# A change to a kernel

A Trainium2 kernel in raw Bass. Each change is traced through the code before it is run; then its result is given, and at the end why.

## The inputs

From the reference program:

~~~python
kernel_name = 'mk_adaln_d1_jaxref_r8_700f6c'
~~~

The reference program's inputs, by name, type and shape:

~~~text
L0_attn_hidden_states: float32 [4, 1024, 128]
L0_attn_Wqkv: float32 [384, 128]
L0_attn_bqkv: float32 [384]
L0_attn_Wd: float32 [128, 128]
L0_attn_bd: float32 [128]
L0_ffn_Wq: float32 [512, 128]
L0_ffn_keys: float32 [4, 128, 2, 64]
L0_ffn_down_embed: float32 [2048, 128]
L0_ffn_up_embed: float32 [2048, 128]
L0_ffn_Wg: float32 [512, 128]
L0_ffn_Wu: float32 [512, 128]
L0_ffn_Wd: float32 [128, 512]
L0_c: float32 [4, 128]
L0_wmod: float32 [128, 768]
~~~

## The kernel

This version passes the check below. Parts that the changes do not touch are left out, as marked.

~~~python
import concourse.bass as bass
from concourse import mybir
from contextlib import ExitStack
F32 = mybir.dt.float32
BF16 = mybir.dt.bfloat16
U32 = mybir.dt.uint32
ALU = mybir.AluOpType
ACT = mybir.ActivationFunctionType
AX = mybir.AxisListType
B, S, D = 4, 1024, 128
P = 128
NI = S // P
H, HD = 16, 8
G2 = H // 2
SCALE = HD ** -0.5
EPS = 1e-5
INTER, RH, NKEY, NEXP, TOPK = 512, 4, 128, 2048, 8
HALF = 64
NB = 32
NC = P // NB
KR = 48
SLOTS = RH * TOPK + 1
BIG = -1.0e30
C_ID, C_MASK, C_BONES = 0, P, 2 * P
C_COS = C_BONES + H
C_SIN = C_COS + S
C_EYE = C_SIN + S
C_DZ = C_EYE + NB * NB
C_IOTA = C_DZ + HD + 1
C_ALL = C_IOTA + TOPK
# ... lines 31 to 36 left out
    hh, d, g2 = row // 64, row // 8 % 8, row % 8
# ... lines 38 to 46 left out
def adaln_block(nc, x, wqkv, bqkv, wd, bd, wq, keys, down, up, wg, wu, wd2, cc, wmod, cst_in, out, STOP=3, dbg=None):
    ctx = ExitStack()
    with ctx:
        def sb(name, shape, dt=F32, at=ctx):
            return at.enter_context(nc.sbuf_tensor(name, shape, dt))
        def sem(name):
            return ctx.enter_context(nc.semaphore(name))
        def dram(name, shape, dt):
            return nc.dram_tensor(name, shape, dt, kind="Internal").ap()
        qs_d = dram("qs_d", [B, 2, KR, G2, S], BF16)
        ks_d = dram("ks_d", [B, 2, KR, G2, S], BF16)
        ed_d = dram("ed_d", [B, P, 2, G2, P], F32)
        rd_d = dram("rd_d", [B * H, P], F32)
        z_d = dram("z_d", [P, 2, NB, NB], F32)
        table = dram("table", [NEXP, 2 * D], F32)
        cst = sb("cst", [P, C_ALL])
        xs = sb("xs", [P, B, NI, D])
        mod = sb("mod", [P, B, 6, D])
# ... lines 65 to 68 left out
        ident = cst[:, C_ID:C_ID + P]
        pb = [ctx.enter_context(nc.psum_tensor(f"pb{i}", [P, 1024], F32)) for i in range(4)]
        names = ("w_in", "tab_in", "c_ready", "wt_ps", "wt_sb", "silu_c", "scb", "mod_ps", "mod_sb", "setup_dve", "pool_c",
                 "bias_ps",
                 "h_ready", "hT_ps", "hT_sb", "var_ready", "sd_ready", "proj", "rope", "parts", "parts_st", "prod_ready",
                 "ld_ps", "ld_sb", "v_ps", "v_sb",
                 "m_ld", "e_ld", "e_done", "rT_sb", "rn_ps", "max_lg", "max_red", "mx_ready", "mT_done", "qm_ready", "e_lg", "exp_done",
                 "av_done", "ed_masked", "ast_ready", "ast2_ready", "r_done", "r_evac", "ed_st", "a_ready",
                 "rd_ready", "rdT_ps", "rdT_sb", "rd_st", "x_ld", "es_ready", "z_ready", "z_st",
                 "vt_ld", "rr_ready", "px_done", "acur", "acc_done",
                 "ac_ready", "at_ps", "at_sb", "y_ps", "h2_ready", "var2", "sd2", "h2T_ps", "h2T_sb", "gu_ps", "sg", "act",
                 "mlp_ps", "q_ps", "q_sb", "sim_ps", "sim_red", "sub_ready", "ex_ready", "idx_ready", "gathered",
                 "dots", "silu_w", "g_free", "out_ready", "out_st", "act_own", "dve", "pool_own", "passed_dve", "passed_pe", "passed_pool")
        s = {n: sem(n) for n in names}
        def link(eng, ins, own, count):
            count[0] += 1
            ins.then_inc(own, 1)
            eng.wait_ge(own, count[0])
        def wait_alone(eng, what, value, passed):
            eng.wait_ge(s[what], value)
            eng.sem_inc(s[passed], 1)
        att = ExitStack()
        v_all = sb("v_all", [P, B, NI, H, HD], at=att)
        ldg = sb("ldg", [P, B, NI, H], at=att)
        km = sb("km", [P, G2, S], BF16, at=att)
        ke = sb("ke", [P, G2, S], BF16, at=att)
        qa = sb("qa", [P, G2, P], BF16, at=att)
        mx = sb("mx", [P, G2, P], BF16, at=att)
        identb = sb("identb", [P, P], BF16, at=att)
        maskb = sb("maskb", [P, P], BF16, at=att)
        prep = ExitStack()
        wnat = sb("wnat", [P, 24, D], at=prep)
        wrow = sb("wrow", [1, 3 * D], at=prep)
# ... lines 102 to 107 left out
        wm = sb("wm", [P, 6 * D], at=prep)
# ... lines 109 to 122 left out
        qm = sb("qm", [P, G2, P], BF16, at=att)
        mraw = sb("mraw", [P, H, 2], at=att)
        mfin = sb("mfin", [P, H], at=att)
        esub = sb("esub", [P, B, H], at=att)
        es = sb("es", [P, B, H], at=att)
        et = sb("et", [P, 2, 8, P], at=att)
        ed = sb("ed", [P, 2, G2, P], at=att)
        ast = sb("ast", [P, NI - 1, H, HD + 1], at=att)
        rsb = sb("rsb", [P, B, H, HD + 1], at=att)
        rdn = sb("rdn", [P, B, H], at=att)
        rn = sb("rn", [P, B, H, HD], at=att)
        rdT = sb("rdT", [B * H, P], at=att)
        xb = sb("xb", [P, 2, NB, NB], at=att)
        rdb = sb("rdb", [P, 2, NB], at=att)
        zb = sb("zb", [P, 2, NB, NB], at=att)
        tb = sb("tb", [P, 2, NB, NB], at=att)
        edb = sb("edb", [P, 2, 2, G2, P], at=att)
        vtb = sb("vtb", [P, 2, H, NB], at=att)
        rts = sb("rts", [P, 4, P], at=att)
        rr = sb("rr", [P, 2, H, HD], at=att)
        acur = sb("acur", [P, 2, H, HD], at=att)
        att.close()
        ffn = ctx
# ... lines 146 to 182 left out
        def chunks_before(i):
            return 4 * sum(2 * (j + 1) for j in range(i))
        def chunk(i, b, n):
            return chunks_before(i) + b * (2 * (i + 1)) + n
        def mcount(i):
            return H * (1 if i < 4 else 2)
        def mlg(i, b, n):
            return 4 * sum(mcount(j) for j in range(i)) + b * mcount(i) + n
        def off(i, b, n):
            return 4 * sum(2 * j for j in range(i)) + b * (2 * i) + n
        def blocks(i, n):
            res = []
            for k in range(4):
                for hh in range(2):
                    g2, j = (4 * n + k, i) if n < 2 else (4 * (n % 2) + k, (n - 2) // 2)
                    res.append((hh * 4 + k, g2, hh, j))
            return res
# ... lines 200 to 202 left out
        pacc = [t.rearrange("p (h d) -> p h d", h=H) for t in (pb[1][:, 512:640], pb[2][:, 0:128])]
        block = ctx.enter_context(nc.Block())
        NSETUP_IN = [0]
        @block.sync
        def _(sp):
            w = s["w_in"]
            def ld(dst, src):
                sp.dma_start(dst, src).then_inc(w, 16)
                NSETUP_IN[0] += 1
            ld(cst[:, :], cst_in)
# ... lines 213 to 230 left out
            with sp.Fori(0, B) as b:
                for qk, dst, order in ((0, qs_d, (0, 0, 1, 1, 0, 2)), (1, ks_d, (0, 1, 0, 1, 2, 0))):
                    sp.wait_ge(s["parts"], 2 * b + qk + 1)
                    for hh in range(2):
                        for r, part in enumerate(order):
                            sp.dma_start(dst[b, hh, r * HD:(r + 1) * HD, :, :].rearrange("d g s -> (d g) s"),
                                         qkp[64 * hh:64 * hh + 64, qk, part, :]).then_inc(s["parts_st"], 16)
            sp.wait_ge(s["parts_st"], 16 * 24 * B)
            if STOP < 2:
                return
            sp.wait_ge(s["pool_c"], 1)
            sp.sem_inc(s["ed_st"], 16)
            def load_max(i, b):
                for hh in range(2):
                    sp.dma_start(km[64 * hh:64 * hh + KR, :, 0:(i + 1) * P], ks_d[b, hh, :, :, 0:(i + 1) * P]).then_inc(s["m_ld"], 16)
                    sp.dma_start(qa[64 * hh:64 * hh + KR, :, :], qs_d[b, hh, :, :, i * P:(i + 1) * P]).then_inc(s["m_ld"], 16)
            def load_exp(i, b):
                for hh in range(2):
                    sp.dma_start(ke[64 * hh:64 * hh + KR, :, 0:(i + 1) * P], ks_d[b, hh, :, :, 0:(i + 1) * P]).then_inc(s["e_ld"], 16)
            def attend_dma(i, b, after):
                step = 4 * i + b
                sp.wait_ge(s["qm_ready"], step + 1)
                if after:
                    load_max(*after)
                sp.wait_ge(s["ed_masked"], step + 1)
                sp.dma_start(ed_d[b], ed[:, :, :, :]).then_inc(s["ed_st"], 16)
                sp.wait_ge(s["e_done"], step + 1)
                if after:
                    load_exp(*after)
            load_max(0, 0)
            load_exp(0, 0)
            for i in range(NI):
                with sp.Fori(0, B - 1) as b:
                    attend_dma(i, b, (i, b + 1))
                attend_dma(i, B - 1, (i + 1, 0) if i < NI - 1 else None)
                sp.wait_ge(s["ed_st"], 64 * (i + 1) + 16)
                sp.wait_ge(s["z_st"], 16 * i) if i else None
                for b in range(B):
                    for c in range(NC):
                        for hh in range(2):
                            sp.dma_start(xb[b * 32 + c * 8:b * 32 + c * 8 + 8, hh, :, :],
                                         ed_d[b, c * NB:(c + 1) * NB, hh, :, c * NB:(c + 1) * NB].rearrange("j g i -> g j i")
                                         ).then_inc(s["x_ld"], 16)
                sp.wait_ge(s["rdT_sb"], i + 1)
                sp.dma_start(rd_d, rdT[:, :]).then_inc(s["rd_st"], 16)
                sp.wait_ge(s["rd_st"], 16 * (i + 1))
                rv = rd_d.rearrange("(b g e) n -> b e g n", b=B, e=2)
                for b in range(B):
                    for c in range(NC):
                        for hh in range(2):
                            sp.dma_start(rdb[b * 32 + c * 8:b * 32 + c * 8 + 8, hh, :], rv[b, hh, :, c * NB:(c + 1) * NB]).then_inc(s["x_ld"], 16)
                sp.wait_ge(s["z_ready"], i + 1)
                sp.dma_start(z_d, zb[:, :, :, :]).then_inc(s["z_st"], 16)
                sp.wait_ge(s["z_st"], 16 * (i + 1))
                zv = z_d.rearrange("(b c g) e k i -> b c e k g i", b=B, c=NC)
                with sp.Fori(0, B // 2) as pair:
                    sp.wait_ge(s["a_ready"], 4 * i + 2 * pair + 1)
                    for m in range(2):
                        b = 2 * pair + m
                        sp.dma_start(edb[:, m, :, :, :], ed_d[b]).then_inc(s["vt_ld"], 16)
                        vv = vtb[:, m, :, :].rearrange("p (g e) i -> p e g i", e=2)
                        for c in range(NC):
                            for hh in range(2):
                                sp.dma_start(vv[c * NB:(c + 1) * NB, hh, :, :], zv[b, c, hh, :, :, :]).then_inc(s["vt_ld"], 16)
            if STOP < 3:
                return
            sp.wait_ge(s["tab_in"], 32)
            sp.wait_ge(s["pool_c"], 2)
            sp.dma_start(gbuf[:, SLOTS - 1, :], table[NEXP - 1:NEXP, :].broadcast_to([P, 2 * D])).then_inc(s["tab_in"], 16)
            with sp.Fori(0, NI) as i:
# ... lines 301 to 303 left out
            sp.wait_ge(s["out_st"], 16 * B * NI)
        @block.gpsimd
        def _(g):
            nc.gpsimd.memset(ones1[:, :], 1.0).then_inc(s["c_ready"], 1)
            nc.gpsimd.memset(km[:, :, :], 1.0).then_inc(s["c_ready"], 1)
            nc.gpsimd.memset(ke[:, :, :], 1.0).then_inc(s["c_ready"], 1)
            nc.gpsimd.memset(qa[:, :, :], 0.0).then_inc(s["c_ready"], 1)
            nc.gpsimd.memset(mx[:, :, :], 0.0).then_inc(s["c_ready"], 1)
            nc.gpsimd.memset(a_all[:, :, :, :, :], 1.0).then_inc(s["c_ready"], 1)
            g.wait_ge(s["c_ready"], 6)
            g.sem_inc(s["pool_c"], 1)
            zero = g.to_reg(0.0)
            last_gathered = g.to_reg(NEXP - 2)
            if STOP < 2:
                return
            for i in range(NI):
                half = (i + 1) // 2
                with g.Fori(0, B) as b:
                    step = 4 * i + b
                    if i:
                        g.wait_ge(s["a_ready"], 4 * i + 1)
                        g.wait_ge(s["av_done"], off(i, b, 0) - 2 * (i - half) + 2)
                        nc.gpsimd.tensor_copy(ast[:, 0:half, :, :], a_all[:, b, 0:half, :, :]).then_inc(s["ast_ready"], 1)
                        if i > half:
                            wait_alone(g, "r_done", step, "passed_pool")
                            nc.gpsimd.tensor_copy(ast[:, half:i, :, :], a_all[:, b, half:i, :, :]).then_inc(s["ast2_ready"], 1)
                    wait_alone(g, "exp_done", chunk(i, b, 1) + 1 + 2, "passed_pool")
                    nc.gpsimd.affine_select(out=ed[:, :, :, :], in_=ed[:, :, :, :], compare_op=ALU.is_ge, fill=zero, base=0,
                                            pattern=[[0, 2], [0, G2], [1, P]], channel_multiplier=-1).then_inc(s["ed_masked"], 1)
            if STOP < 3:
                return
            g.wait_ge(s["a_ready"], 4 * NI + 1)
            nc.gpsimd.memset(gbuf[:, :, :], 0.0).then_inc(s["pool_own"], 1)
            g.wait_ge(s["pool_own"], 1)
            g.sem_inc(s["pool_c"], 1)
            g.wait_ge(s["tab_in"], 48)
            with g.Fori(0, NI) as i:
                g.wait_ge(s["at_ps"], i + 1)
                nc.gpsimd.tensor_copy(ac[:, :, :, :], a_all[:, :, i, :, 0:HD]).then_inc(s["ac_ready"], 1)
                wait_alone(g, "idx_ready", i + 1, "passed_pool")
                for t in range(B):
# ... lines 345 to 350 left out
        def _(a):
# ... lines 352 to 367 left out
            a.sem_inc(s["exp_done"], 2)
            def exps(i, b):
                step = 4 * i + b
                for n in range(2 * (i + 1)):
                    a.wait_ge(s["e_lg"], chunk(i, b, n) + 1)
                    src = pb[1 + n % 2][:, :].rearrange("p (e k i) -> p e k i", e=2, k=4)
                    if n < 2:
                        if n == 0:
                            a.wait_ge(s["ed_st"], 16 * (step + 1))
                        dst = ed[:, :, 4 * n:4 * n + 4, :]
                    else:
                        a.wait_ge(s["av_done"], off(i, b, n - 2) + 1)
                        dst = et[:, n % 2, :, :].rearrange("p (e k) i -> p e k i", e=2)
                    nc.scalar.activation(dst, src, ACT.Exp, scale=SCALE).then_inc(s["exp_done"], 1)
                a.wait_ge(s["r_done"], step + 1)
                nc.scalar.activation(rts[:, :, :].rearrange("p g n -> p (g n)"), pb[3][:, 0:512], ACT.Copy).then_inc(s["rT_sb"], 1)
            for i in range(NI):
                with a.Fori(0, B - 1) as b:
                    exps(i, b)
                a.wait_ge(s["mx_ready"], 4 * (i + 1))
                nc.scalar.activation(es[:, :, :], esub[:, :, :], ACT.Exp, scale=SCALE).then_inc(s["es_ready"], 1)
                exps(i, B - 1)
                with a.Fori(0, B // 2) as pair:
                    for c in range(NC):
                        rows = slice(c * NB, (c + 1) * NB)
                        for m in range(2):
                            n = 8 * (2 * i + pair) + 2 * c + m
                            a.wait_ge(s["px_done"], n + 1)
                            if c == 0:
                                a.wait_ge(s["a_ready"], 4 * i + 2 * pair + 1)
                            nc.scalar.activation(acur[rows, m, :, :], px[m][rows, :, :], ACT.Copy).then_inc(s["acur"], 1)
            if STOP < 3:
                return
# ... lines 401 to 421 left out
        def _(pe):
# ... lines 423 to 431 left out
            pe.wait_ge(s["wt_sb"], 6)
            for b in range(B):
                if b:
                    pe.wait_ge(s["mod_sb"], b)
                mm(pb[0][:, 0:512], scb[:, b, :], wm[:, 0:512], start=True, stop=True)
                mm(pb[0][:, 512:768], scb[:, b, :], wm[:, 512:768], start=True, stop=True).then_inc(s["mod_ps"], 1)
            pe.wait_ge(s["c_ready"], 6)
            pe.wait_ge(s["setup_dve"], 1)
            for n in range(4):
                last = mm(pb[3][:, n:n + 1], brow[0:1, n, :], ones1[0:1, 0:1], start=True, stop=True)
            last.then_inc(s["bias_ps"], 1)
            with pe.Fori(0, B) as b:
                pe.wait_ge(s["h_ready"], b + 1)
# ... lines 445 to 468 left out
            def max_units(i, b):
                n = 0
                for h in range(H):
                    g2, hh = h // 2, h % 2
                    for c0 in range(0, (i + 1) * P, 512):
                        c1 = min(c0 + 512, (i + 1) * P)
                        if n == 0:
                            pe.wait_ge(s["m_ld"], 64 * (4 * i + b + 1))
                        bank = pb[0][:, (n % 2) * 512:(n % 2) * 512 + 512]
                        if n >= 2:
                            pe.wait_ge(s["max_red"], mlg(i, b, n - 1))
                        last = mm(bank[:, 0:c1 - c0], qa[64 * hh:64 * hh + KR, g2, :], km[64 * hh:64 * hh + KR, g2, c0:c1],
                                  start=True, stop=c1 < (i + 1) * P)
                        if c1 == (i + 1) * P:
                            last = mm(bank[:, i * P - c0:i * P - c0 + P], identb[:, :], maskb[:, :], start=False, stop=True)
                        last.then_inc(s["max_lg"], 1)
                        n += 1
                        yield
            def turn_maxima(i, b):
                pe.wait_ge(s["mx_ready"], 4 * i + b + 1)
                for g2 in range(G2):
                    last = mm(pb[0][:, g2 * P:(g2 + 1) * P], mx[:, g2, :], identb[:, :], start=True, stop=True)
                last.then_inc(s["mT_done"], 1)
            def attend(i, b, after):
                step = 4 * i + b
# ... lines 494 to 498 left out
                def multiply(n):
                    if n >= 2:
                        pe.wait_ge(s["exp_done"], chunk(i, b, n) + 3)
                        if n == 2:
                            pe.wait_ge(s["ast_ready"], 4 * (i - 1) + b + 1)
                        if n == 2 + 2 * half:
                            pe.wait_ge(s["ast2_ready"], 4 * (i - 2) + b + 1)
                    elif n == 0:
                        pe.wait_ge(s["ed_masked"], step + 1)
                    for k, g2, hh, j in blocks(i, n):
                        h = 2 * g2 + hh
                        q = h % 4
                        rhs = et[:, n % 2, k, :] if n >= 2 else ed[:, hh, g2, :]
                        lhs = ast[:, j, h, :] if n >= 2 else cst[:, C_DZ:C_DZ + HD + 1]
                        last = mm(rT[32 * q:32 * q + HD + 1, h // 4, :], lhs, rhs, start=q not in started, stop=True, skip_group_check=True)
                        started.add(q)
                    return last
                pe.wait_ge(s["e_ld"], 32 * (step + 1))
                pe.wait_ge(s["qm_ready"], step + 1)
                for n in range(total):
                    pe.wait_ge(s["exp_done"], chunk(i, b, n) + 1)
                    for k, g2, hh, j in blocks(i, n):
                        last = mm(pb[1 + n % 2][:, k * P:(k + 1) * P], ke[64 * hh:64 * hh + KR + 2, g2, j * P:(j + 1) * P],
                                  qm[64 * hh:64 * hh + KR + 2, g2, :], start=True, stop=True)
                    last.then_inc(s["e_lg"], 1)
                    if n == total - 1:
                        pe.wait_ge(s["e_lg"], chunk(i, b, n) + 1)
                        pe.sem_inc(s["e_done"], 1)
                    for _ in range(share):
                        next(units, None)
                    if n >= 3:
                        multiply(n - 1).then_inc(s["av_done"], 1)
                for _ in units:
                    pass
                if total > 2:
                    multiply(total - 1).then_inc(s["av_done"], 1)
                multiply(0)
                last = multiply(1)
                last.then_inc(s["r_done"], 1)
                if after:
                    turn_maxima(*after)
                pe.wait_ge(s["rT_sb"], step + 1)
                if i:
                    pe.wait_ge(s["r_evac"], step)
                for g4 in range(4):
                    last = mm(pb[3][:, 512 + g4 * P:512 + (g4 + 1) * P], rts[:, g4, :], ident, start=True, stop=True)
                last.then_inc(s["rn_ps"], 1)
            for _ in max_units(0, 0):
                pass
            turn_maxima(0, 0)
            for i in range(NI):
                with pe.Fori(0, B - 1) as b:
                    attend(i, b, (i, b + 1))
                attend(i, B - 1, (i + 1, 0) if i < NI - 1 else None)
                pe.wait_ge(s["rd_ready"], i + 1)
                mm(pb[1][0:B * H, 0:P], rdn[:, :, :].rearrange("p b h -> p (b h)"), ident, start=True, stop=True).then_inc(s["rdT_ps"], 1)
                with pe.Fori(0, B // 2) as pair:
                    two = 2 * i + pair
                    pe.wait_ge(s["vt_ld"], 2 * 16 * 9 * (two + 1))
                    for c in range(NC):
                        rows = slice(c * NB, (c + 1) * NB)
                        for m in range(2):
                            wait_alone(pe, "rr_ready", 8 * two + 2 * c + m + 1, "passed_pe")
                            for h in range(H):
                                last = mm(px[m][rows, h, :], vtb[rows, m, h, :], rr[rows, m, h, :], start=True, stop=True, skip_group_check=True)
                            last.then_inc(s["px_done"], 1)
                        if c < NC - 1:
                            for m in range(2):
                                wait_alone(pe, "acur", 8 * two + 2 * c + m + 1, "passed_pe")
                                for h in range(H):
                                    for to in range(c + 1, NC):
                                        last = mm(pacc[m][to * NB:(to + 1) * NB, h, :], edb[rows, m, h % 2, h // 2, to * NB:(to + 1) * NB],
                                                  acur[rows, m, h, :], start=(c == 0 and h == 0), stop=True, skip_group_check=True)
                                last.then_inc(s["acc_done"], 1)
                pe.wait_ge(s["acur"], 16 * (i + 1))
            if STOP < 3:
                return
            pe.sem_inc(s["at_ps"], 1)
            with pe.Fori(0, NI) as i:
# ... lines 578 to 592 left out
                for c in range(4):
                    if c >= 2:
                        pe.wait_ge(s["act"], 4 * i + c - 1)
                    mm(pb[1 + c % 2][:, 0:512], wT[:, 8 + c, :], hx, start=True, stop=True)
                    mm(pb[1 + c % 2][:, 512:1024], wT[:, 12 + c, :], hx, start=True, stop=True).then_inc(s["gu_ps"], 1)
                for c in range(4):
                    if c >= 2:
                        pe.wait_ge(s["q_sb"], 4 * i + c - 1)
                    mm(pb[0][:, (c % 2) * 512:(c % 2) * 512 + 512], wT[:, 4 + c, :], hx, start=True, stop=True).then_inc(s["q_ps"], 1)
                pe.wait_ge(s["act"], 4 * i + 4)
                for t in range(B):
# ... lines 604 to 618 left out
        def _(v):
            V = nc.vector
            n = [0]
            def lk(ins):
                link(v, ins, s["dve"], n)
            def restart():
                v.sem_clear(s["dve"])
                n[0] = 0
            v.wait_ge(s["w_in"], 16 * NSETUP_IN[0])
            v.wait_ge(s["c_ready"], 6)
            V.tensor_copy(identb[:, :], ident)
            lk(V.tensor_copy(maskb[:, :], cst[:, C_MASK:C_MASK + P]))
            v.wait_ge(s["wt_sb"], 1)
            for qk in range(2):
                src = wT[:, qk, :].rearrange("p (g e d) -> p e d g", g=G2, e=2)
                bsrc = wrow[0:1, qk * D:(qk + 1) * D].rearrange("p (g e d) -> p e d g", g=G2, e=2)
# ... lines 635 to 662 left out
            with v.Fori(0, B) as b:
# ... lines 664 to 671 left out
                v.wait_ge(s["dve"], n[0])
                V.tensor_scalar(rs[:, :], mv[:, :, 1], EPS, None, ALU.add).then_inc(s["var_ready"], 1)
                v.wait_ge(s["sd_ready"], b + 1)
                lk(V.reciprocal(rs[:, :], sd[:, :]))
# ... lines 676 to 699 left out
            v.sem_inc(s["a_ready"], 1)
# ... lines 701 to 704 left out
            def maxima(i, b):
                k = 0
                nch = 1 if i < 4 else 2
                for h in range(H):
                    for c in range(nch):
                        w = min(512, (i + 1) * P - 512 * c)
                        v.wait_ge(s["max_lg"], mlg(i, b, k) + 1)
                        V.reduce_max(mraw[:, h, c:c + 1], pb[0][:, (k % 2) * 512:(k % 2) * 512 + w], AX.X).then_inc(s["max_red"], 1)
                        k += 1
                v.wait_ge(s["max_red"], mlg(i, b, k))
                if nch == 2:
                    lk(V.tensor_tensor(mfin[:, :], mraw[:, :, 0], mraw[:, :, 1], ALU.max))
# ... lines 717 to 723 left out
                if i:
                    v.wait_ge(s["es_ready"], i)
                lk(V.tensor_tensor(eb, lb, mrow[:, :, :, KR], ALU.add))
                V.tensor_tensor(eb, eb, mrow[:, :, :, KR + 1], ALU.add).then_inc(s["mx_ready"], 1)
            def shifted_queries(i, b):
                v.wait_ge(s["mT_done"], 4 * i + b + 1)
                V.tensor_tensor(qm[:, :, :].rearrange("p g n -> p (g n)"), qa[:, :, :].rearrange("p g n -> p (g n)"), pb[0][:, :], ALU.add).then_inc(s["qm_ready"], 1)
            def attend_dve(i, b, after):
                restart()
                if after:
                    maxima(*after)
                    shifted_queries(*after)
                v.wait_ge(s["rn_ps"], 4 * i + b + 1)
                V.tensor_copy(rsb[:, b, :, :].rearrange("p (g q) d -> p g q d", g=4), rback[:, :, :, 0:HD + 1]).then_inc(s["r_evac"], 1)
            maxima(0, 0)
            shifted_queries(0, 0)
            for i in range(NI):
# ... lines 741 to 744 left out
                v.wait_ge(s["r_evac"], 4 * (i + 1))
                V.reciprocal(rdn[:, :, :], rsb[:, :, :, HD]).then_inc(s["rd_ready"], 1)
                v.wait_ge(s["es_ready"], i + 1)
                v.wait_ge(s["rd_ready"], i + 1)
                v.wait_ge(s["rdT_ps"], i + 1)
                V.tensor_copy(rdT[:, :], pb[1][0:B * H, 0:P]).then_inc(s["rdT_sb"], 1)
                lk(V.tensor_tensor(rn[:, :, :, :], v_all[:, :, i, :, :], es[:, :, :].unsqueeze(3).broadcast_to([P, B, H, HD]), ALU.mult))
                lk(V.tensor_tensor(rn[:, :, :, :], rn[:, :, :, :], rsb[:, :, :, 0:HD], ALU.add))
                lk(V.tensor_tensor(rn[:, :, :, :], rn[:, :, :, :], rdn[:, :, :].unsqueeze(3).broadcast_to([P, B, H, HD]), ALU.mult))
                if i:
                    v.wait_ge(s["z_st"], 16 * i)
                for e in range(2):
                    lk(V.tensor_copy(zb[:, e, :, :].rearrange("p k i -> p (k i)"), cst[:, C_EYE:C_EYE + NB * NB]))
                v.wait_ge(s["x_ld"], 16 * 64 * (i + 1))
                lk(V.tensor_tensor(xb[:, :, :, :], xb[:, :, :, :], rdb[:, :, :].unsqueeze(2).broadcast_to([P, 2, NB, NB]), ALU.mult))
                for j in range(NB - 1):
                    w, u = NB - 1 - j, j + 1
                    lk(V.tensor_tensor(tb[:, :, 0:u, 0:w], xb[:, :, j:j + 1, u:].broadcast_to([P, 2, u, w]),
                                       zb[:, :, 0:u, j:j + 1].broadcast_to([P, 2, u, w]), ALU.mult))
                    ins = V.tensor_tensor(zb[:, :, 0:u, u:], zb[:, :, 0:u, u:], tb[:, :, 0:u, 0:w], ALU.add)
                    if j < NB - 2:
                        lk(ins)
                    else:
                        ins.then_inc(s["z_ready"], 1)
                with v.Fori(0, B // 2) as pair:
                    two = 2 * i + pair
                    restart()
                    for c in range(NC):
                        rows = slice(c * NB, (c + 1) * NB)
                        for m in range(2):
                            b = 2 * pair + m
                            if c == 0:
                                V.tensor_copy(rr[rows, m, :, :], rn[rows, b, :, :]).then_inc(s["rr_ready"], 1)
                            else:
                                v.wait_ge(s["acc_done"], 6 * two + 2 * (c - 1) + m + 1)
                                lk(V.tensor_tensor(rr[rows, m, :, :], pacc[m][rows, :, :], rdn[rows, b, :].unsqueeze(2).broadcast_to([NB, H, HD]), ALU.mult))
                                V.tensor_tensor(rr[rows, m, :, :], rr[rows, m, :, :], rn[rows, b, :, :], ALU.add).then_inc(s["rr_ready"], 1)
                    for m in range(2):
                        v.wait_ge(s["acur"], 8 * two + 7 + m)
                        V.tensor_copy(a_all[:, 2 * pair + m, i, :, 0:HD], acur[:, m, :, :]).then_inc(s["a_ready"], 1)
            if STOP < 3:
                return
            v.sem_inc(s["g_free"], 1)
            with v.Fori(0, NI) as i:
# ... lines 789 to 799 left out
                v.wait_ge(s["dve"], n[0])
                V.tensor_scalar(rs2[:, :], mv2[:, :, 1], EPS, None, ALU.add).then_inc(s["var2"], 1)
                v.wait_ge(s["sd2"], i + 1)
                lk(V.reciprocal(rs2[:, :], sd2[:, :]))
# ... lines 804 to 826 left out
                TH = B * RH
# ... lines 828 to 876 left out
def kernel(**inputs):
# ... lines 878 to 885 left out
    args = [nc.dram_tensor(n, a.shape, mybir.dt.from_np(a.dtype), kind="ExternalInput").ap() for n, a in arrays.items()]
    args.append(nc.dram_tensor("out", (B, S, D), F32, kind="ExternalOutput").ap())
# ... lines 888 to 891 left out
~~~

## The check

Each version is built for the chip and then run in the instruction-level simulator with its race detector on. The run must end, and the outputs must be finite and agree with the reference within bounds. A version can fail by a data race, a semaphore race, a deadlock, NaN or inf, wrong values, a read of memory that it has not written, or a refusal by the build. The simulator fills memory that was never written with NaN and refuses most reads of bytes that still belong to an earlier tile.

## Change 1, to the kernel above

~~~diff
--- before.py
+++ after.py
@@ -55,7 +55,7 @@
             return nc.dram_tensor(name, shape, dt, kind="Internal").ap()
         qs_d = dram("qs_d", [B, 2, KR, G2, S], BF16)
         ks_d = dram("ks_d", [B, 2, KR, G2, S], BF16)
-        ed_d = dram("ed_d", [B, P, 2, G2, P], F32)
+        ed_d = dram("ed_d", [B, P, G2, 2, P], F32)
         rd_d = dram("rd_d", [B * H, P], F32)
         z_d = dram("z_d", [P, 2, NB, NB], F32)
         table = dram("table", [NEXP, 2 * D], F32)
@@ -72,9 +72,9 @@
                  "bias_ps",
                  "h_ready", "hT_ps", "hT_sb", "var_ready", "sd_ready", "proj", "rope", "parts", "parts_st", "prod_ready",
                  "ld_ps", "ld_sb", "v_ps", "v_sb",
-                 "m_ld", "e_ld", "e_done", "rT_sb", "rn_ps", "max_lg", "max_red", "mx_ready", "mT_done", "qm_ready", "e_lg", "exp_done",
+                 "m_ld", "kd_ld", "ke_ld", "ke2_ld", "q_ld", "rT_sb", "rn_ps", "max_lg", "max_red", "mx_ready", "mT_done", "qm_ready", "e_lg", "exp_done",
                  "av_done", "ed_masked", "ast_ready", "ast2_ready", "r_done", "r_evac", "ed_st", "a_ready",
-                 "rd_ready", "rdT_ps", "rdT_sb", "rd_st", "x_ld", "es_ready", "z_ready", "z_st",
+                 "rd_ready", "rdT_ps", "rdT_sb", "rd_st", "x_ld", "r_ld", "es_ready", "z_ready", "z_st",
                  "vt_ld", "rr_ready", "px_done", "acur", "acc_done",
                  "ac_ready", "at_ps", "at_sb", "y_ps", "h2_ready", "var2", "sd2", "h2T_ps", "h2T_sb", "gu_ps", "sg", "act",
                  "mlp_ps", "q_ps", "q_sb", "sim_ps", "sim_red", "sub_ready", "ex_ready", "idx_ready", "gathered",
@@ -92,6 +92,7 @@
         ldg = sb("ldg", [P, B, NI, H], at=att)
         km = sb("km", [P, G2, S], BF16, at=att)
         ke = sb("ke", [P, G2, S], BF16, at=att)
+        kd = sb("kd", [P, G2, P], BF16, at=att)
         qa = sb("qa", [P, G2, P], BF16, at=att)
         mx = sb("mx", [P, G2, P], BF16, at=att)
         identb = sb("identb", [P, P], BF16, at=att)
@@ -126,7 +127,7 @@
         esub = sb("esub", [P, B, H], at=att)
         es = sb("es", [P, B, H], at=att)
         et = sb("et", [P, 2, 8, P], at=att)
-        ed = sb("ed", [P, 2, G2, P], at=att)
+        ed = sb("ed", [P, G2, 2, P], at=att)
         ast = sb("ast", [P, NI - 1, H, HD + 1], at=att)
         rsb = sb("rsb", [P, B, H, HD + 1], at=att)
         rdn = sb("rdn", [P, B, H], at=att)
@@ -136,7 +137,7 @@
         rdb = sb("rdb", [P, 2, NB], at=att)
         zb = sb("zb", [P, 2, NB, NB], at=att)
         tb = sb("tb", [P, 2, NB, NB], at=att)
-        edb = sb("edb", [P, 2, 2, G2, P], at=att)
+        edb = sb("edb", [P, 2, H, P], at=att)
         vtb = sb("vtb", [P, 2, H, NB], at=att)
         rts = sb("rts", [P, 4, P], at=att)
         rr = sb("rr", [P, 2, H, HD], at=att)
@@ -240,58 +241,71 @@
                 return
             sp.wait_ge(s["pool_c"], 1)
             sp.sem_inc(s["ed_st"], 16)
-            def load_max(i, b):
+            steps = [(i, b) for i in range(NI) for b in range(B)]
+            def load_km(i, b):
                 for hh in range(2):
                     sp.dma_start(km[64 * hh:64 * hh + KR, :, 0:(i + 1) * P], ks_d[b, hh, :, :, 0:(i + 1) * P]).then_inc(s["m_ld"], 16)
-                    sp.dma_start(qa[64 * hh:64 * hh + KR, :, :], qs_d[b, hh, :, :, i * P:(i + 1) * P]).then_inc(s["m_ld"], 16)
-            def load_exp(i, b):
+            def load_qa(i, b):
                 for hh in range(2):
-                    sp.dma_start(ke[64 * hh:64 * hh + KR, :, 0:(i + 1) * P], ks_d[b, hh, :, :, 0:(i + 1) * P]).then_inc(s["e_ld"], 16)
-            def attend_dma(i, b, after):
-                step = 4 * i + b
-                sp.wait_ge(s["qm_ready"], step + 1)
+                    sp.dma_start(qa[64 * hh:64 * hh + KR, :, :], qs_d[b, hh, :, :, i * P:(i + 1) * P]).then_inc(s["q_ld"], 16)
+            def load_kd(i, b):
+                for hh in range(2):
+                    sp.dma_start(kd[64 * hh:64 * hh + KR, :, :], ks_d[b, hh, :, :, i * P:(i + 1) * P]).then_inc(s["kd_ld"], 16)
+            def load_ke(i, b, part):
+                half = (i + 1) // 2
+                j0, j1 = ((0, half), (half, i))[part]
+                for hh in range(2):
+                    sp.dma_start(ke[64 * hh:64 * hh + KR, :, j0 * P:j1 * P], ks_d[b, hh, :, :, j0 * P:j1 * P]
+                                 ).then_inc(s[("ke_ld", "ke2_ld")[part]], 16)
+            load_km(0, 0)
+            load_qa(0, 0)
+            load_kd(0, 0)
+            sp.wait_ge(s["mx_ready"], 1)
+            load_km(0, 1)
+            for n, (i, b) in enumerate(steps):
+                after = steps[n + 1] if n + 1 < len(steps) else None
+                half = (i + 1) // 2
                 if after:
-                    load_max(*after)
-                sp.wait_ge(s["ed_masked"], step + 1)
+                    ia, ha = after[0], (after[0] + 1) // 2
+                    sp.wait_ge(s["qm_ready"], n + 1)
+                    load_qa(*after)
+                    sp.wait_ge(s["e_lg"], chunk(i, b, 1) + 1)
+                    load_kd(*after)
+                sp.wait_ge(s["ed_masked"], n + 1)
                 sp.dma_start(ed_d[b], ed[:, :, :, :]).then_inc(s["ed_st"], 16)
-                sp.wait_ge(s["e_done"], step + 1)
+                sp.wait_ge(s["ed_st"], 16 * (n + 2))
+                for c in range(NC):
+                    sp.dma_start(xb[b * 32 + c * 8:b * 32 + c * 8 + 8, :, :, :],
+                                 ed_d[b, c * NB:(c + 1) * NB, :, :, c * NB:(c + 1) * NB].rearrange("j g e i -> g e j i")
+                                 ).then_inc(s["x_ld"], 16)
                 if after:
-                    load_exp(*after)
-            load_max(0, 0)
-            load_exp(0, 0)
-            for i in range(NI):
-                with sp.Fori(0, B - 1) as b:
-                    attend_dma(i, b, (i, b + 1))
-                attend_dma(i, B - 1, (i + 1, 0) if i < NI - 1 else None)
-                sp.wait_ge(s["ed_st"], 64 * (i + 1) + 16)
-                sp.wait_ge(s["z_st"], 16 * i) if i else None
-                for b in range(B):
-                    for c in range(NC):
-                        for hh in range(2):
-                            sp.dma_start(xb[b * 32 + c * 8:b * 32 + c * 8 + 8, hh, :, :],
-                                         ed_d[b, c * NB:(c + 1) * NB, hh, :, c * NB:(c + 1) * NB].rearrange("j g i -> g j i")
-                                         ).then_inc(s["x_ld"], 16)
-                sp.wait_ge(s["rdT_sb"], i + 1)
-                sp.dma_start(rd_d, rdT[:, :]).then_inc(s["rd_st"], 16)
-                sp.wait_ge(s["rd_st"], 16 * (i + 1))
-                rv = rd_d.rearrange("(b g e) n -> b e g n", b=B, e=2)
-                for b in range(B):
-                    for c in range(NC):
-                        for hh in range(2):
-                            sp.dma_start(rdb[b * 32 + c * 8:b * 32 + c * 8 + 8, hh, :], rv[b, hh, :, c * NB:(c + 1) * NB]).then_inc(s["x_ld"], 16)
-                sp.wait_ge(s["z_ready"], i + 1)
-                sp.dma_start(z_d, zb[:, :, :, :]).then_inc(s["z_st"], 16)
-                sp.wait_ge(s["z_st"], 16 * (i + 1))
-                zv = z_d.rearrange("(b c g) e k i -> b c e k g i", b=B, c=NC)
-                with sp.Fori(0, B // 2) as pair:
-                    sp.wait_ge(s["a_ready"], 4 * i + 2 * pair + 1)
-                    for m in range(2):
-                        b = 2 * pair + m
-                        sp.dma_start(edb[:, m, :, :, :], ed_d[b]).then_inc(s["vt_ld"], 16)
-                        vv = vtb[:, m, :, :].rearrange("p (g e) i -> p e g i", e=2)
+                    if ia:
+                        sp.wait_ge(s["e_lg"], chunk(i, b, 2 + 2 * min(ha, i) - 1) + 1)
+                        load_ke(*after, 0)
+                    if n + 2 < len(steps):
+                        sp.wait_ge(s["mx_ready"], n + 2)
+                        load_km(*steps[n + 2])
+                    if ia > ha:
+                        sp.wait_ge(s["e_lg"], chunk(i, b, 2 * (i + 1) - 1) + 1)
+                        load_ke(*after, 1)
+                if b == B - 1:
+                    sp.wait_ge(s["rdT_sb"], i + 1)
+                    sp.dma_start(rd_d, rdT[:, :]).then_inc(s["rd_st"], 16)
+                    sp.wait_ge(s["rd_st"], 16 * (i + 1))
+                    rv = rd_d.rearrange("(b g e) (c n) -> b c g e n", b=B, e=2, c=NC)
+                    for bb in range(B):
                         for c in range(NC):
-                            for hh in range(2):
-                                sp.dma_start(vv[c * NB:(c + 1) * NB, hh, :, :], zv[b, c, hh, :, :, :]).then_inc(s["vt_ld"], 16)
+                            sp.dma_start(rdb[bb * 32 + c * 8:bb * 32 + c * 8 + 8, :, :], rv[bb, c]).then_inc(s["r_ld"], 16)
+                    sp.wait_ge(s["z_ready"], i + 1)
+                    sp.dma_start(z_d, zb[:, :, :, :]).then_inc(s["z_st"], 16)
+                    sp.wait_ge(s["z_st"], 16 * (i + 1))
+                    zv = z_d.rearrange("(b c g) e k i -> b c k (g e) i", b=B, c=NC)
+                    for pair in range(B // 2):
+                        sp.wait_ge(s["a_ready"], 4 * i + 2 * pair + 1)
+                        for m in range(2):
+                            sp.dma_start(edb[:, m, :, :], ed_d[2 * pair + m].rearrange("j g e i -> j (g e) i")).then_inc(s["vt_ld"], 16)
+                            for c in range(NC):
+                                sp.dma_start(vtb[c * NB:(c + 1) * NB, m, :, :], zv[2 * pair + m, c]).then_inc(s["vt_ld"], 16)
             if STOP < 3:
                 return
             sp.wait_ge(s["tab_in"], 32)
@@ -307,10 +321,11 @@
             nc.gpsimd.memset(ones1[:, :], 1.0).then_inc(s["c_ready"], 1)
             nc.gpsimd.memset(km[:, :, :], 1.0).then_inc(s["c_ready"], 1)
             nc.gpsimd.memset(ke[:, :, :], 1.0).then_inc(s["c_ready"], 1)
+            nc.gpsimd.memset(kd[:, :, :], 1.0).then_inc(s["c_ready"], 1)
             nc.gpsimd.memset(qa[:, :, :], 0.0).then_inc(s["c_ready"], 1)
             nc.gpsimd.memset(mx[:, :, :], 0.0).then_inc(s["c_ready"], 1)
             nc.gpsimd.memset(a_all[:, :, :, :, :], 1.0).then_inc(s["c_ready"], 1)
-            g.wait_ge(s["c_ready"], 6)
+            g.wait_ge(s["c_ready"], 7)
             g.sem_inc(s["pool_c"], 1)
             zero = g.to_reg(0.0)
             last_gathered = g.to_reg(NEXP - 2)
@@ -374,7 +389,7 @@
                     if n < 2:
                         if n == 0:
                             a.wait_ge(s["ed_st"], 16 * (step + 1))
-                        dst = ed[:, :, 4 * n:4 * n + 4, :]
+                        dst = ed[:, 4 * n:4 * n + 4, :, :].rearrange("p k e i -> p e k i")
                     else:
                         a.wait_ge(s["av_done"], off(i, b, n - 2) + 1)
                         dst = et[:, n % 2, :, :].rearrange("p (e k) i -> p e k i", e=2)
@@ -435,7 +450,7 @@
                     pe.wait_ge(s["mod_sb"], b)
                 mm(pb[0][:, 0:512], scb[:, b, :], wm[:, 0:512], start=True, stop=True)
                 mm(pb[0][:, 512:768], scb[:, b, :], wm[:, 512:768], start=True, stop=True).then_inc(s["mod_ps"], 1)
-            pe.wait_ge(s["c_ready"], 6)
+            pe.wait_ge(s["c_ready"], 7)
             pe.wait_ge(s["setup_dve"], 1)
             for n in range(4):
                 last = mm(pb[3][:, n:n + 1], brow[0:1, n, :], ones1[0:1, 0:1], start=True, stop=True)
@@ -473,7 +488,8 @@
                     for c0 in range(0, (i + 1) * P, 512):
                         c1 = min(c0 + 512, (i + 1) * P)
                         if n == 0:
-                            pe.wait_ge(s["m_ld"], 64 * (4 * i + b + 1))
+                            pe.wait_ge(s["m_ld"], 32 * (4 * i + b + 1))
+                            pe.wait_ge(s["q_ld"], 32 * (4 * i + b + 1))
                         bank = pb[0][:, (n % 2) * 512:(n % 2) * 512 + 512]
                         if n >= 2:
                             pe.wait_ge(s["max_red"], mlg(i, b, n - 1))
@@ -508,22 +524,23 @@
                     for k, g2, hh, j in blocks(i, n):
                         h = 2 * g2 + hh
                         q = h % 4
-                        rhs = et[:, n % 2, k, :] if n >= 2 else ed[:, hh, g2, :]
+                        rhs = et[:, n % 2, k, :] if n >= 2 else ed[:, g2, hh, :]
                         lhs = ast[:, j, h, :] if n >= 2 else cst[:, C_DZ:C_DZ + HD + 1]
                         last = mm(rT[32 * q:32 * q + HD + 1, h // 4, :], lhs, rhs, start=q not in started, stop=True, skip_group_check=True)
                         started.add(q)
                     return last
-                pe.wait_ge(s["e_ld"], 32 * (step + 1))
+                pe.wait_ge(s["kd_ld"], 32 * (step + 1))
                 pe.wait_ge(s["qm_ready"], step + 1)
                 for n in range(total):
                     pe.wait_ge(s["exp_done"], chunk(i, b, n) + 1)
+                    if n == 2:
+                        pe.wait_ge(s["ke_ld"], 32 * (4 * (i - 1) + b + 1))
+                    if n == 2 + 2 * half:
+                        pe.wait_ge(s["ke2_ld"], 32 * (4 * (i - 2) + b + 1))
                     for k, g2, hh, j in blocks(i, n):
-                        last = mm(pb[1 + n % 2][:, k * P:(k + 1) * P], ke[64 * hh:64 * hh + KR + 2, g2, j * P:(j + 1) * P],
-                                  qm[64 * hh:64 * hh + KR + 2, g2, :], start=True, stop=True)
+                        keys_of = kd[64 * hh:64 * hh + KR + 2, g2, :] if n < 2 else ke[64 * hh:64 * hh + KR + 2, g2, j * P:(j + 1) * P]
+                        last = mm(pb[1 + n % 2][:, k * P:(k + 1) * P], keys_of, qm[64 * hh:64 * hh + KR + 2, g2, :], start=True, stop=True)
                     last.then_inc(s["e_lg"], 1)
-                    if n == total - 1:
-                        pe.wait_ge(s["e_lg"], chunk(i, b, n) + 1)
-                        pe.sem_inc(s["e_done"], 1)
                     for _ in range(share):
                         next(units, None)
                     if n >= 3:
@@ -532,11 +549,10 @@
                     pass
                 if total > 2:
                     multiply(total - 1).then_inc(s["av_done"], 1)
-                multiply(0)
-                last = multiply(1)
-                last.then_inc(s["r_done"], 1)
                 if after:
                     turn_maxima(*after)
+                multiply(0)
+                multiply(1).then_inc(s["r_done"], 1)
                 pe.wait_ge(s["rT_sb"], step + 1)
                 if i:
                     pe.wait_ge(s["r_evac"], step)
@@ -554,7 +570,7 @@
                 mm(pb[1][0:B * H, 0:P], rdn[:, :, :].rearrange("p b h -> p (b h)"), ident, start=True, stop=True).then_inc(s["rdT_ps"], 1)
                 with pe.Fori(0, B // 2) as pair:
                     two = 2 * i + pair
-                    pe.wait_ge(s["vt_ld"], 2 * 16 * 9 * (two + 1))
+                    pe.wait_ge(s["vt_ld"], 2 * 16 * 5 * (two + 1))
                     for c in range(NC):
                         rows = slice(c * NB, (c + 1) * NB)
                         for m in range(2):
@@ -567,7 +583,7 @@
                                 wait_alone(pe, "acur", 8 * two + 2 * c + m + 1, "passed_pe")
                                 for h in range(H):
                                     for to in range(c + 1, NC):
-                                        last = mm(pacc[m][to * NB:(to + 1) * NB, h, :], edb[rows, m, h % 2, h // 2, to * NB:(to + 1) * NB],
+                                        last = mm(pacc[m][to * NB:(to + 1) * NB, h, :], edb[rows, m, h, to * NB:(to + 1) * NB],
                                                   acur[rows, m, h, :], start=(c == 0 and h == 0), stop=True, skip_group_check=True)
                                 last.then_inc(s["acc_done"], 1)
                 pe.wait_ge(s["acur"], 16 * (i + 1))
@@ -625,7 +641,7 @@
                 v.sem_clear(s["dve"])
                 n[0] = 0
             v.wait_ge(s["w_in"], 16 * NSETUP_IN[0])
-            v.wait_ge(s["c_ready"], 6)
+            v.wait_ge(s["c_ready"], 7)
             V.tensor_copy(identb[:, :], ident)
             lk(V.tensor_copy(maskb[:, :], cst[:, C_MASK:C_MASK + P]))
             v.wait_ge(s["wt_sb"], 1)
@@ -755,7 +771,8 @@
                     v.wait_ge(s["z_st"], 16 * i)
                 for e in range(2):
                     lk(V.tensor_copy(zb[:, e, :, :].rearrange("p k i -> p (k i)"), cst[:, C_EYE:C_EYE + NB * NB]))
-                v.wait_ge(s["x_ld"], 16 * 64 * (i + 1))
+                v.wait_ge(s["x_ld"], 16 * 16 * (i + 1))
+                v.wait_ge(s["r_ld"], 16 * 16 * (i + 1))
                 lk(V.tensor_tensor(xb[:, :, :, :], xb[:, :, :, :], rdb[:, :, :].unsqueeze(2).broadcast_to([P, 2, NB, NB]), ALU.mult))
                 for j in range(NB - 1):
                     w, u = NB - 1 - j, j + 1
~~~

### Trace

1. Hunks in order.
 - `ed_d` and `ed` swap `2, G2` to `G2, 2`; `edb` becomes `[P, 2, H, P]`; `kd` is new, `[P, G2, P]` BF16.
 - Semaphores `e_ld`, `e_done` leave; `kd_ld`, `ke_ld`, `ke2_ld`, `q_ld`, `r_ld` come.
 - The SP program is unrolled over 32 steps: separate loads of `km`, `qa`, `kd` and two parts of `ke`; `xb` is loaded per step; `rdb`, `vtb`, `edb` use fewer DMAs.
 - Pool: a seventh memset, count 7. ACT: `dst` view of `ed`.
 - PE: new waits, `keys_of`, `turn_maxima` before `multiply(0)`, `vt_ld` factor 5, `edb` index `h`.
 - DVE: `c_ready` 7, `x_ld` 256 per i, `r_ld` 256 per i.

2. Head order. ACT writes `ed[:, 4n:4n+4]` seen as `p e k i`, shape [128,2,4,128], equal to `src` `(e k i)`. Block k lands at g2 = 4n+k, which `rhs = ed[:, g2, hh, :]` reads. `edb` merges `(g e)`, so h = 2g+e, matching `edb[rows, m, h, ...]` where h//2, h%2 stood before. `zv` gives `k (g e) i`: strides in `z_d` are g 2048, e 1024, so the merge is exact, shape [32,16,32], like `vtb[c rows, m]`. `rv[bb, c]` is [8,2,32], like `rdb[8 rows]`. All indices agree.

3. `xb` load: source [8 g, 2 e, 32 j, 32 i] from strides 256, 128, 2048, 1; destination 8 partitions, then 2048 contiguous elements in order e, j, i. Does a later destination dim step a partition? No, partitions come from dim 0 alone, as the Trainium skill (DMA: Bandwidth & Descriptors) requires. The source has four dims before merging; g and e merge to one dim of 16 with step 128, leaving three. The Trainium skill does not say how many dims one DMA may carry, so some build risk remains here.

4. `affine_select` keeps `pattern=[[0, 2], [0, G2], [1, P]]` while `ed` is now `[P, G2, 2, P]`. Both outer steps are 0, the counts multiply to 16 either way, and `ed` is contiguous, so the element at flat place t gets i = t mod 128 in both orders. The mask i − p ≥ 0 is unchanged in value. Only a builder comparing shapes dim by dim would object, and no printed line shows that.

5. Counts. `x_ld`: 4 DMAs per step, 16 per i, 256: `16 * 16 * (i + 1)`. `r_ld`: 4·4 = 16 DMAs, 256. `vt_ld`: per pair 2·(1+4) = 10 DMAs, 160 = `2 * 16 * 5`. `m_ld`, `q_ld`, `kd_ld`: two DMAs, 32 per step. `ke_ld` starts at i = 1: 32·(4(i−1)+b+1). `ke2_ld`: needs ia > ha; ia = 1 has ha = 1, none; ia = 2 has ha = 1, so it starts at i = 2 as `4 * (i - 2)` says. For i = 1 the PE would wait at n = 4, beyond its chunks 0..3. `ed_st` starts at 16, so n+1 stores give 16(n+2). Every count agrees.

6. Is `kd` overwritten while read? `keys_of` uses `kd` only for n < 2; SP waits `e_lg` at `chunk(i, b, 1) + 1` before `load_kd(*after)`. The rows past KR need ones: `memset(kd, 1.0)`, then `c_ready` 7, `pool_c`, then the first load. Ordered.

7. `ke` part 0 for the next step writes j < ha. Readers of j < ha are chunks up to 2+2·ha−1. Trip i=0,b=3: ia=1, ha=1, min(1,0)=0, waits chunk 1; chunk 2 does not exist. Middle, i=2,b=3: ia=3, ha=2, waits chunk 5, the last, so block 1 (loaded by `ke2` for i=2) is finished. Last, i=7: ha=4, waits chunk 9, blocks 0..3; concurrent readers use j ≥ 4, disjoint. Part 1 waits the last chunk. The increments sit on the final matmul of a chunk, and matmuls complete in program order (the Trainium skill, TensorE), so earlier reads are done.

8. `km` is reloaded for step n+2 after `mx_ready` n+2, which `maxima` of step n+1 gives after its last `max_red`; every max matmul of n+1 has then finished. `qa` is reloaded for n+1 after `qm_ready` n+1, the DVE's read of `qa`; the max matmuls of step n precede that. Neither buffer can have two loads in flight on one semaphore, since each gate follows the PE's wait for the previous load.

9. `turn_maxima` now comes ahead of `multiply(0)`. Can `qm` be overwritten early? `mT_done` follows all logit matmuls of the step in PE order, so `shifted_queries` cannot write while they read. It uses `pb[0]`; the row accumulation lies in `rT`, copied by ACT from `pb[3][:, 0:512]`, another bank, so no bits are cleared there. The next step's max units write `pb[0]` only after `qm_ready` at the top of `attend`, which covers the DVE read.

10. Does that move close a cycle? `r_done` of step n now needs `mx_ready` n+2, hence `maxima(after)`, hence for b = 3 `es_ready` i+1. ACT raises that after `exps(i, 2)`, whose `r_done` belongs to an earlier PE step, and after `mx_ready` 4(i+1), raised in the DVE's trip b = 2. No edge returns to step (i,3).

11. SP order against PE. In attend(n) the first max unit needs `q_ld` n+2 loads: SP issues them at the top of trip n after `qm_ready` n+1. `m_ld` for step n+1 was issued in trip n−1 after `mx_ready` n+1. Chunk 2 needs `ke_ld` from trip n−1, behind `ed_masked` n, which earlier chunks feed. At b = 3 SP sits through `rdT_sb`, `z_ready` and `a_ready` 4i+1, 4i+3, but everything attend(i,3) wants is already issued; qa and the rest for the following step come afterwards, when PE reaches it. Removed `e_done` is replaced by `e_lg` waits, and no printed line still names it. No deadlock is seen.

12. Early `xb` loads. Step 4(i+1) writes `xb` while the DVE could still be solving i? SP passed `z_ready` i+1 in the trip before, and the last read of `xb` is followed by an `lk` before that increment. `ed_d[b]` is rewritten at step n+4: the `xb` reads are covered by `x_ld` through `z_ready`; the `edb` reads by PE's `vt_ld` wait, which precedes attend(i+1,0), its exps and `ed_masked`. `edb` and `vtb` reuse is gated by `a_ready`, after the final `px` products. `rd_d` and `rdb` reuse is covered by `r_ld` through `z_ready`.

13. Space: `kd` adds 2 KiB per partition in `att`, ahead of `prep`, so its early memset does not lie on preparation buffers; the total cannot be formed. Parts of `attend`, `maxima`, constants and `kernel` are left out, including the definitions of `half`, `share` and `total`.

14. Weighing: no order, count or index fault was found. The riskiest new access is the two-part overwrite of `ke`, its first part closed by `sp.wait_ge(s["e_lg"], chunk(i, b, 2 + 2 * min(ha, i) - 1) + 1)`. The residual risk is a build refusal over the four-dim `xb` DMA or the unchanged `affine_select` pattern, neither supported by a printed line. The forecast is a pass.

Verdict before the run: it passes the check (chance of passing: 77 in 100).

### Result

The version passed the check.

## Why change 1 passed

A near version failed with a data race:

~~~text
RaceCondition: Single-core race (core 0)
WRITE(wm) without proper synchronization with prior op WRITE(kd) which is Pool instruction #8, but this WRITE is only synchronized with Pool instructions through #4. The current op is SDMA packets on HWDGE queue of SP (qSPDynamicHW) engines 0,1,2,3,4,5,6,7,8,9,10,11,12,13,14,15 (#14 on engine 0).
Prior Instruction I-1232 :  PL Memset out=[dt.bfloat16@kd_set:[[1024, 128], [1, 1024]]] mode=Const constant=16256  update:S[c_ready]++1
[cut]
~~~

From that version to this one:

~~~diff
--- before.py
+++ after.py
@@ -93,4 +93,5 @@
         km = sb("km", [P, G2, S], BF16, at=att)
         ke = sb("ke", [P, G2, S], BF16, at=att)
+        kd = sb("kd", [P, G2, P], BF16, at=att)
         qa = sb("qa", [P, G2, P], BF16, at=att)
         mx = sb("mx", [P, G2, P], BF16, at=att)
@@ -128,5 +129,4 @@
         et = sb("et", [P, 2, 8, P], at=att)
         ed = sb("ed", [P, G2, 2, P], at=att)
-        kd = sb("kd", [P, G2, P], BF16, at=att)
         ast = sb("ast", [P, NI - 1, H, HD + 1], at=att)
         rsb = sb("rsb", [P, B, H, HD + 1], at=att)
~~~

The easiest place to break was the address of the new `kd`. Pool writes it at the very start, `nc.gpsimd.memset(kd[:, :, :], 1.0)`, with no wait before it, while the setup loads still run.

In this version `kd = sb("kd", [P, G2, P], BF16, at=att)` stands between `ke` and `qa`, above `prep = ExitStack()`. It is therefore live together with `wm`, which comes later under `at=prep`, and the two cannot share bytes. `km`, `ke`, `qa` and `mx`, also memset at the start, stand above `prep` too.

The near version declared `kd` after `ed`, below the `prep` buffers. Its message names the pair: an SP-queue DMA's WRITE of `wm` against the Pool Memset of `kd`, the DMA being synchronized with Pool only through #4 while the memset is #8. So the two shared bytes there. That `prep` is closed before that line is likely, as those lines are left out. The SP program's first printed wait on Pool, `sp.wait_ge(s["pool_c"], 1)`, comes after the setup.

The deciding rule comes from the code and the message: memory reused between stacks needs an order between the old and new writers. Whether a chip run would be harmed was not run.

The trace in hindsight. The forecast was right. Step 13 decided it: `kd` lies in `att` "ahead of `prep`, so its early memset does not lie on preparation buffers". Step 14 instead named the `ke` overwrite as the riskiest access, whose `e_lg` gate does hold.

Step 1 is false in "`rdb`, `vtb`, `edb` use fewer DMAs": `edb` keeps one per `m`. `rdb` falls from 32 to 16 per i, `vtb` from 8 to 4 per `m`.

The result settles the doubts in steps 3 and 4: neither the `xb` DMA nor the old `affine_select` pattern is refused. Step 9 placed `rT` in `pb[3]` from the copy line, since its definition is left out.

Step 11 is wrong in "the rest for the following step come afterwards": at b = 3 the trip issues `kd` and `ke` for (i+1, 0) and `km` for (i+1, 1) before the `rdT_sb` wait, so of what attend(i+1, 0) wants only `qa` for (i+1, 1) comes later. Its finding of no deadlock stands.

To carry over. When a change adds a buffer that is memset at kernel start, check that it is declared before any scoped stack whose bytes are later reused; otherwise, where it shares bytes with the old buffers, its first write needs an order against the loads into them and every other read or write of them.
